# Reworked weight staging and layer-norm scheduling in the fused attention and ternary FFN kernel: abs-sum tile order, resident w3 tiles, residual spill, square-root placement

A Trainium2 kernel in raw Bass for eight cores, reviewed for correctness before it was run.

## The reference

~~~python
import numpy as np
import jax
import jax.numpy as jnp
def _softmax(x, axis=-1):
    return jax.nn.softmax(x, axis=axis)
def _gelu(x):
    return jax.nn.gelu(x, approximate=True)
def _silu(x):
    return jax.nn.silu(x)
def _sigmoid(x):
    return jax.nn.sigmoid(x)
def _layernorm(x, axis=-1, eps=1e-5):
    m = jnp.mean(x, axis=axis, keepdims=True)
    v = jnp.var(x, axis=axis, keepdims=True)
    return (x - m) / jnp.sqrt(v + eps)
def _scatter_add(tgt, idx, src, axis=0):
    return tgt.at[idx].add(src)
def _segment_sum(src, seg, n):
    return jax.ops.segment_sum(src, seg, n)
kernel_name = 'mk_seq_postln_d1_jaxref_2048_3f3499'
def setup_inputs(seed: int = 0):
    np.random.seed(seed)
    _w = jnp.asarray
    def _L0_attn_setup():
        import jax, jax.numpy as jnp
        import numpy as np
        B, S, E, H, G = (2, 2048, 2048, 16, 4)
        D = E // H
        key = jax.random.key(seed)
        ks = jax.random.split(key, 7)
        scale = 1.0 / np.sqrt(E)
        x = jax.random.normal(ks[0], (B, S, E), dtype=jnp.float32)
        Wq = jax.random.normal(ks[1], (H, E, D), dtype=jnp.float32) * scale
        bq = jax.random.normal(ks[2], (H, D), dtype=jnp.float32) * 0.02
        Wk = jax.random.normal(ks[3], (G, E, D), dtype=jnp.float32) * scale
        bk = jax.random.normal(ks[4], (G, D), dtype=jnp.float32) * 0.02
        Wv = jax.random.normal(ks[5], (G, E, D), dtype=jnp.float32) * scale
        bv = jax.random.normal(ks[6], (G, D), dtype=jnp.float32) * 0.02
        return {'x': x, 'Wq': Wq, 'bq': bq, 'Wk': Wk, 'bk': bk, 'Wv': Wv, 'bv': bv}
    _L0_attn_in = _L0_attn_setup()
    def _L0_ffn_setup():
        import jax, jax.numpy as jnp
        import numpy as np
        D_MODEL = 2048
        HIDDEN = int(2 * D_MODEL * 4 / 3)
        def ternary_quant(w):
            s = jnp.mean(jnp.abs(w))
            q = jnp.clip(jnp.round(w / s), -1.0, 1.0) * s
            return w + jax.lax.stop_gradient(q - w)
        key = jax.random.key(seed)
        k0, k1, k2, k3 = jax.random.split(key, 4)
        x = jax.random.normal(k0, (4, 4096, D_MODEL), dtype=jnp.float32)
        std_in = 1.0 / np.sqrt(D_MODEL)
        std_h = 1.0 / np.sqrt(HIDDEN)
        w1 = jax.random.uniform(k1, (HIDDEN, D_MODEL), jnp.float32, -std_in, std_in)
        w3 = jax.random.uniform(k2, (HIDDEN, D_MODEL), jnp.float32, -std_in, std_in)
        w2 = jax.random.uniform(k3, (D_MODEL, HIDDEN), jnp.float32, -std_h, std_h)
        return {'x': x, 'w1': w1, 'w3': w3, 'w2': w2}
    _L0_ffn_in = _L0_ffn_setup()
    _d = {
        "L0_attn_x": _L0_attn_in["x"],
        "L0_attn_Wq": _L0_attn_in["Wq"],
        "L0_attn_bq": _L0_attn_in["bq"],
        "L0_attn_Wk": _L0_attn_in["Wk"],
        "L0_attn_bk": _L0_attn_in["bk"],
        "L0_attn_Wv": _L0_attn_in["Wv"],
        "L0_attn_bv": _L0_attn_in["bv"],
        "L0_ffn_w1": _L0_ffn_in["w1"],
        "L0_ffn_w3": _L0_ffn_in["w3"],
        "L0_ffn_w2": _L0_ffn_in["w2"],
    }
    _x0 = _d["L0_attn_x"]
    _d["L0_attn_x"] = jax.random.normal(jax.random.fold_in(jax.random.key(seed), 1), (4, 2048, 2048), dtype=_x0.dtype)
    del _x0
    return _d
def reference(L0_attn_x, L0_attn_Wq, L0_attn_bq, L0_attn_Wk, L0_attn_bk, L0_attn_Wv, L0_attn_bv, L0_ffn_w1, L0_ffn_w3, L0_ffn_w2):
    def _L0_attn_ref(x, Wq, bq, Wk, bk, Wv, bv):
        import jax, jax.numpy as jnp
        import numpy as np
        B, S, E, H, G = (2, 2048, 2048, 16, 4)
        D = E // H
        h, e, d = Wq.shape
        g = Wk.shape[0]
        per = h // g
        s = x.shape[1]
        q = jnp.einsum('bse,hed->bhsd', x, Wq) + bq[None, :, None, :]
        kg = jnp.einsum('bse,ged->bgsd', x, Wk) + bk[None, :, None, :]
        vg = jnp.einsum('bse,ged->bgsd', x, Wv) + bv[None, :, None, :]
        k = jnp.repeat(kg, per, axis=1)
        v = jnp.repeat(vg, per, axis=1)
        scores = jnp.einsum('bhqd,bhkd->bhqk', q, k) * (1.0 / np.sqrt(d))
        causal = jnp.triu(jnp.ones((s, s), dtype=bool), k=1)
        scores = jnp.where(causal[None, None, :, :], -jnp.inf, scores)
        attn = jax.nn.softmax(scores, axis=-1)
        out = jnp.einsum('bhqk,bhkd->bhqd', attn, v)
        return out.transpose(0, 2, 1, 3).reshape(x.shape[0], s, h * d)
    def _L0_ffn_ref(x, w1, w3, w2):
        import jax, jax.numpy as jnp
        import numpy as np
        D_MODEL = 2048
        HIDDEN = int(2 * D_MODEL * 4 / 3)
        def ternary_quant(w):
            s = jnp.mean(jnp.abs(w))
            q = jnp.clip(jnp.round(w / s), -1.0, 1.0) * s
            return w + jax.lax.stop_gradient(q - w)
        w1q = ternary_quant(w1)
        w3q = ternary_quant(w3)
        w2q = ternary_quant(w2)
        h1 = jnp.einsum('bsd,hd->bsh', x, w1q)
        h3 = jnp.einsum('bsd,hd->bsh', x, w3q)
        g = jax.nn.silu(h1) * h3
        return jnp.einsum('bsh,dh->bsd', g, w2q)
    x = L0_attn_x
    x = _layernorm(x + _L0_attn_ref(x, L0_attn_Wq, L0_attn_bq, L0_attn_Wk, L0_attn_bk, L0_attn_Wv, L0_attn_bv), axis=-1)
    x = _layernorm(x + _L0_ffn_ref(x, L0_ffn_w1, L0_ffn_w3, L0_ffn_w2), axis=-1)
    return x
~~~

## The kernel before

This version passed the check below.

~~~python
import numpy as np
import ml_dtypes
import concourse.bass as bass
import concourse.mybir as mybir
from concourse.bass_utils import run_bass_kernel_spmd
F32 = mybir.dt.float32
BF16 = mybir.dt.bfloat16
AF = mybir.ActivationFunctionType
ALU = mybir.AluOpType
AX = mybir.AxisListType
BB, SS, EE, HH, GG, DD = 4, 2048, 2048, 16, 4, 128
HID, HIDP, NHC, NEC = 5461, 5504, 43, 16
NW2 = 44
CSM = float(np.float32(1.0 / np.sqrt(128.0)))
WCNT = float(np.float32(0.5 / (HID * EE)))
NF = 10
LAG = 2
C_ONE, C_BQ, C_BK, C_OTH, C_EPS = 0, 128, 144, 148, 156
CF = 160
R0, R1, R2, R3, RC = 0, 32768, 98304, 157952, 198912
UNITS = [[(b, 0)] for b in range(8)] + [[(8, 0), (9, 512)], [(10, 0), (11, 512)],
                                        [(12, 0), (13, 256), (14, 512), (15, 640)]]
NU = len(UNITS)
def _own(v, s):
    return 2 * s + (s & 1) if v == 0 else 2 * s + 1 - (s & 1)
class Prog:
    ENG = ("pe", "act", "dve", "pool", "sp")
    def __init__(self, nc):
        self.nc = nc
        self.sem = {}
        self.cnt = {}
        self.seen = {e: {} for e in self.ENG}
        self.todo = {e: [] for e in self.ENG}
        for e in ("pe", "act", "dve", "pool"):
            self.newsem(e)
    def newsem(self, name):
        self.sem[name] = self.nc.alloc_semaphore("s_" + name)
        self.cnt[name] = 0
    def wait(self, eng, after):
        for tok in after:
            if tok is None:
                continue
            name, val = tok
            if self.seen[eng].get(name, 0) < val:
                self.seen[eng][name] = val
                s = self.sem[name]
                self.todo[eng].append(lambda e, s=s, val=val: e.wait_ge(s, val))
    def put(self, eng, fn, after=(), sig=True):
        self.wait(eng, after)
        if not sig:
            self.todo[eng].append(fn)
            return None
        s = self.sem[eng]
        self.cnt[eng] += 1
        self.todo[eng].append(lambda e, fn=fn, s=s: fn(e).then_inc(s, 1))
        return (eng, self.cnt[eng])
    def dma(self, eng, out, in_, name, after=()):
        self.wait(eng, after)
        if name not in self.sem:
            self.newsem(name)
        s = self.sem[name]
        self.cnt[name] += 16
        self.todo[eng].append(lambda e, s=s: e.dma_start(out=out, in_=in_).then_inc(s, 16))
        return (name, self.cnt[name])
    def flush(self, blk):
        def run(eng):
            def body(e):
                for fn in self.todo[eng]:
                    fn(e)
            return body
        blk.sync(run("sp"))
        blk.gpsimd(run("pool"))
        blk.scalar(run("act"))
        blk.vector(run("dve"))
        blk.tensor(run("pe"))
def _build_nc():
    nc = bass.Bass("TRN2", target_bir_lowering=False)
    d_xT = nc.dram_tensor("xT", [4, 128, 8192], F32, kind="ExternalInput").ap()
    d_xq = nc.dram_tensor("xq", [8, 128, EE], F32, kind="ExternalInput").ap()
    d_wq = nc.dram_tensor("wq_sb", [HH, 128, 2048], F32, kind="ExternalInput").ap()
    d_wk = nc.dram_tensor("wk_sb", [GG, 128, 2048], F32, kind="ExternalInput").ap()
    d_wv = nc.dram_tensor("wv_sb", [128, 8192], F32, kind="ExternalInput").ap()
    d_w1 = nc.dram_tensor("w1_sb", [NHC, 128, 2048], F32, kind="ExternalInput").ap()
    d_w3 = nc.dram_tensor("w3_sb", [NHC, 128, 2048], F32, kind="ExternalInput").ap()
    d_w2 = nc.dram_tensor("w2_sb", [NW2, 128, 2048], F32, kind="ExternalInput").ap()
    d_cf = nc.dram_tensor("constf", [128, CF], F32, kind="ExternalInput").ap()
    d_bv = nc.dram_tensor("bvf", [128, 512], F32, kind="ExternalInput").ap()
    d_cb = nc.dram_tensor("constb", [128, 256], BF16, kind="ExternalInput").ap()
    d_out = nc.dram_tensor("out", [8, 128, EE], F32, kind="ExternalOutput").ap()
    d_sp = nc.dram_tensor("x1spill", [8, 128, EE], F32).ap()
    base = (nc.sbuf_base + 31) // 32 * 32
    def at(name, off, n, dt):
        return nc.alloc_sbuf_tensor_at(name, [128, n], dt, offset=base + off)
    X = [at("X%d" % c, (R0, R0 + 16384, R1, R1 + 16384)[c], 8192, BF16) for c in range(4)]
    WK = [at("WK%d" % g, R1 + 32768 + g * 4096, 2048, BF16) for g in range(GG)]
    WV = at("WV", R1 + 49152, 8192, BF16)
    XR = [at("XR%d" % s, R1 + s * 8192, 2048, F32) for s in range(8)]
    KT = [at("KT%d" % g, R2 + g * 4096, 2048, BF16) for g in range(GG)]
    VT = at("VT", R2 + 16384, 16 * 520, BF16)
    QT = [at("QT%d" % i, R2 + 33024 + i * 2048, 1024, BF16) for i in range(3)]
    WQ = [at("WQ%d" % i, R2 + 39168 + i * 4096, 2048, BF16) for i in range(3)]
    PT = [at("PT%d" % i, R2 + 51456 + i * 2048, 1024, BF16) for i in range(4)]
    BV = at("BV", R2 + 51456, 512, F32)
    ST = [at("ST%d" % i, R3 + i * 8192, 2048, F32) for i in range(5)]
    XB = [at("XB%d" % i, R2 + 35072 + i * 4096, 2048, BF16) for i in range(4)]
    XT = at("XT", R0, 16384, BF16)
    s_loc = list(range(8, 17)) + [26, 27, 28] + list(range(17, 25))
    g_loc = [25] + s_loc + list(range(8))
    SILF = [at("SILF%d" % i, R2 + s_loc[i] * 2048, 512, F32) for i in range(2 * NF)]
    G = [at("G%d" % i, R2 + g_loc[i] * 2048 if i < 29 else R1 + (i - 29) * 2048, 1024, BF16)
         for i in range(NHC)]
    QNE = [at("QNE%d" % i, R2 + i * 4096, 2048, BF16) for i in range(4)]
    QNL = [at("QNL%d" % i, R3 + 24576 + i * 4096, 2048, BF16) for i in range(4)]
    W2F = [at("W2F%d" % i, R1 + 28672 + i * 8192, 2048, F32) for i in range(3)]
    W2Q = [at("W2Q%d" % i, R1 + 28672 + 24576 + i * 4096, 2048, BF16) for i in range(3)]
    X2 = [at("X2_%d" % t, R0 + t * 8192 if t < 4 else R3 + (t - 4) * 8192, 2048, F32)
          for t in range(8)]
    CB = at("CB", RC, 256, BF16)
    CFT = at("CFT", RC + 1280, CF, F32)
    ACC = at("ACC", RC + 1920, 3 * 96, F32)
    SM = at("SM", RC + 3072, 256, F32)
    BNS = at("BNS", RC + 4096, 8 * 24, F32)
    RCA = at("RCA", RC + 4864, 128, F32)
    VO = at("VO", RC + 5376, 8 * 520, BF16)
    SIL = [at("SIL%d" % i, RC + 5376 + i * 2048, 512, F32) for i in range(2)]
    psum = nc.alloc_psum_tensor("ps", [128, 4096], F32)
    def bank(i, n=512, off=0):
        return psum[:, i * 512 + off:i * 512 + off + n]
    identb = CB[:, 0:128]
    tri = CB[:, 128:256]
    ones128 = CFT[:, C_ONE:C_ONE + 128]
    def col(t, i, n=1):
        return t[:, i:i + n]
    S_SUM, S_T, S_NT, S_NS = 0, 3, 6, 9
    S_MV, S_RSTD, S_NMR = 24, 48, 56
    S_MV2, S_RSTD2, S_NMR2, S_STD = 64, 80, 88, 96
    p = Prog(nc)
    put, dma = p.put, p.dma
    t_cf = dma("sp", CFT[:], d_cf, "cf")
    t_cb = dma("sp", CB[:], d_cb, "cb")
    t_bv = dma("sp", BV[:], d_bv, "bv")
    CHUNKS = (2, 3, 0, 1)
    t_wk, t_wv, t_x = [None] * GG, [None] * 2, [[None] * 4 for _ in range(4)]
    def load_x(c):
        for qu in range(4):
            t_x[c][qu] = dma("pool", X[c][:, qu * 2048:(qu + 1) * 2048],
                             d_xT[c][:, qu * 2048:(qu + 1) * 2048], "x%d%d" % (c, qu))
    t_wk[0] = dma("pool", WK[0][:], d_wk[0], "wk0")
    load_x(CHUNKS[0])
    for g in range(1, GG):
        t_wk[g] = dma("pool", WK[g][:], d_wk[g], "wk%d" % g)
    for hf in range(2):
        t_wv[hf] = dma("pool", WV[:, hf * 4096:(hf + 1) * 4096],
                       d_wv[:, hf * 4096:(hf + 1) * 4096], "wv%d" % hf)
    for c in CHUNKS[1:]:
        load_x(c)
    t_wq = [None] * HH
    q_done = [None] * HH
    def load_wq(h):
        t_wq[h] = dma("pool", WQ[h % 3][:], d_wq[h], "wq%d" % (h % 3),
                      [q_done[h - 3]] if h >= 3 else [])
    for h in range(3):
        load_wq(h)
    vt4 = VT[:].rearrange("p (k d) -> p k d", d=130)
    t_ones = put("dve", lambda e: e.memset(vt4[:, :, 128:129], 1.0))
    vo4 = VO[:].rearrange("p (k d) -> p k d", d=130)
    NAB = 2 * NHC
    WT = ([("w1", i) for i in range(NF)] + [("w3", i) for i in range(NF)]
          + [(w, i) for i in range(NF, NHC) for w in ("w1", "w3")])
    NWT = len(WT)
    PRE = 8
    EARLY = [4, 3, 3]
    LATE = [4, 2, 2, 3, 3, 3, 3]
    spq = [("a", j) for j in range(PRE + 48)]
    ja = PRE + 48
    for k in range(NF):
        spq.append(("w", k))
        n = (EARLY + LATE)[k]
        spq += [("a", j) for j in range(ja, ja + n)]
        ja += n
    assert ja == NAB
    NE = len(spq)
    spq += [("w", k) for k in range(NF, NWT)]
    sp_slot = [n % 5 if n < NE else (n - NE) % 3 for n in range(len(spq))]
    sp_at = [0]
    slot_free = [[] for _ in range(5)]
    t_ab, ab_slot = [None] * NAB, [None] * NAB
    t_wt, wt_slot = [None] * NWT, [None] * NWT
    def pump():
        while sp_at[0] < len(spq) and slot_free[sp_slot[sp_at[0]]] is not None:
            kind, i = spq[sp_at[0]]
            s = sp_slot[sp_at[0]]
            sp_at[0] += 1
            w, r = (("w1", i) if i < NHC else ("w3", i - NHC)) if kind == "a" else WT[i]
            t = dma("sp", ST[s][:], (d_w1 if w == "w1" else d_w3)[r], "st%d" % s,
                    slot_free[s] + (t_x[3] if kind == "a" and i == 0 else []))
            slot_free[s] = None
            if kind == "a":
                t_ab[i], ab_slot[i] = t, s
            else:
                t_wt[i], wt_slot[i] = t, s
    ab_done = [[], [], []]
    ab_col = [0, 0, 0]
    def abs_tile(eng, j, parts):
        s = ab_slot[j]
        which = 0 if j < NHC else 1
        n = 2048 // parts
        toks = []
        for k in range(parts):
            a = col(ACC, which * 96 + ab_col[which])
            ab_col[which] += 1
            b = ST[s][:, k * n:(k + 1) * n]
            if eng == "act":
                toks.append(put("act", lambda e, a=a, b=b: e.activation(b, b, AF.Abs, accum_out=a),
                                [t_ab[j]]))
            else:
                toks.append(put("dve", lambda e, a=a, b=b: e.tensor_reduce(
                    a, b, AX.X, ALU.add, apply_absolute_value=True), [t_ab[j]]))
            if k == parts - 1:
                slot_free[s] = toks
                ab_done[which] = ab_done[which] + toks
                pump()
            yield
    pump()
    ab_next = [0]
    def abs_go(eng, parts):
        j = ab_next[0]
        ab_next[0] += 1
        for _ in abs_tile(eng, j, parts):
            yield
    def drain(gen):
        for _ in gen:
            pass
    bfree = [[] for _ in range(8)]
    u = 0
    kv_done = []
    t_kend, t_vend = [None] * 4, [None] * 4
    for c in CHUNKS:
        for g in range(GG):
            b = u % 8
            u += 1
            p.wait("pe", bfree[b] + [t_wk[g]])
            for ec in range(NEC):
                t = put("pe", lambda e, b=b, g=g, c=c, ec=ec: e.matmul(
                    bank(b), WK[g][:, ec * 128:(ec + 1) * 128], X[c][:, ec * 512:(ec + 1) * 512],
                    start=(ec == 0), stop=(ec == NEC - 1)),
                    [t_x[c][ec // 4]], sig=(ec == NEC - 1))
            t_kend[c] = t
            t = put("dve", lambda e, b=b, g=g, c=c: e.tensor_scalar(
                KT[g][:, c * 512:(c + 1) * 512], bank(b), CFT[:, C_BK + g:C_BK + g + 1], CSM,
                ALU.add, ALU.mult), [t, t_cf])
            bfree[b] = [t]
        bs = [(u + tt) % 8 for tt in range(4)]
        u += 4
        t_pv = [None] * 4
        def v_mm(tt, ecs):
            b = bs[tt]
            for ec in ecs:
                t_pv[tt] = put("pe", lambda e, b=b, c=c, tt=tt, ec=ec: e.matmul(
                    bank(b), X[c][:, ec * 512 + tt * 128:ec * 512 + (tt + 1) * 128],
                    WV[:, ec * 512:(ec + 1) * 512],
                    start=(ec == 0), stop=(ec == NEC - 1)),
                    (bfree[b] if ec == 0 else []) + [t_wv[ec // 8]], sig=(ec == NEC - 1))
        def v_out(tt):
            kb = c * 4 + tt
            t = put("dve", lambda e, b=bs[tt], kb=kb: e.tensor_tensor(
                vt4[:, kb * 4:kb * 4 + 4, 0:128],
                bank(b).rearrange("p (g d) -> p g d", g=4),
                BV[:].rearrange("p (g d) -> p g d", g=4), ALU.add), [t_pv[tt], t_bv])
            bfree[bs[tt]] = [t]
            if kb >= 8:
                t = put("dve", lambda e, kb=kb: e.tensor_scalar(
                    vo4[:, (kb - 8) * 4:(kb - 7) * 4, 0:129], vt4[:, kb * 4:kb * 4 + 4, 0:129],
                    CFT[:, C_OTH + kb - 8:C_OTH + kb - 7], None, ALU.mult), [t, t_ones])
            return t
        if c == CHUNKS[0]:
            for tt in range(4):
                v_mm(tt, range(8))
            for tt in range(4):
                v_mm(tt, range(8, NEC))
        else:
            for tt in range(4):
                v_mm(tt, range(NEC))
        for tt in range(4):
            kv_done = [v_out(tt)]
        t_vend[c] = t_pv[3]
    for _ in range(PRE):
        drain(abs_go("act", 1))
    t_xr = [dma("pool", XR[s][:], d_xq[s], "xr%d" % s,
                [t_vend[3] if s < 4 else t_kend[1] if s < 6 else t_vend[1]]) for s in range(8)]
    q_ready = [[None, None] for _ in range(HH)]
    def q_mm(h, hf, ec, b):
        if ec == 0:
            p.wait("pe", bfree[b] + [t_wq[h]] + (q_free[h] if hf == 0 else []))
        t = put("pe", lambda e: e.matmul(
            bank(b), WQ[h % 3][:, ec * 128:(ec + 1) * 128], X[hf][:, ec * 512:(ec + 1) * 512],
            start=(ec == 0), stop=(ec == NEC - 1)), sig=(ec == NEC - 1))
        if ec == NEC - 1:
            q_pe[(h, hf)] = (t, b)
            if hf == 1:
                q_done[h] = t
    def q_evac(h, hf):
        t, b = q_pe[(h, hf)]
        t = put("dve", lambda e: e.tensor_scalar(
            QT[h % 3][:, hf * 512:(hf + 1) * 512], bank(b), CFT[:, C_BQ + h:C_BQ + h + 1], None,
            ALU.add), [t] + (q_free[h] if hf == 0 else []))
        bfree[b] = [t]
        q_ready[h][hf] = t
    q_pe = {}
    q_free = {h: [] for h in range(HH)}
    for hf in range(2):
        for ec in range(NEC):
            q_mm(0, hf, ec, 7 if hf else 3)
        q_evac(0, hf)
    load_wq(3)
    def o_bank(h, s):
        if h == HH - 1:
            return (4, 4, 4, 7, 5, 5, 6, 6)[s]
        return (4, 4, 4, 5, 5, 5, 6, 6)[s]
    def o_off(h, s):
        return 132 * (s - min(r for r in range(8) if o_bank(h, r) == o_bank(h, s)))
    def oslot(h, s, n=129):
        return bank(o_bank(h, s), n, o_off(h, s))
    O_END = {4: 5, 5: 9, 6: 10, 7: 7}
    NST = HH * NU
    t_sc, t_ex, t_mk, t_av = [None] * NST, [None] * NST, [None] * NST, [None] * NST
    t_orel = {b: list(bfree[b]) for b in (4, 5, 6)}
    t_oall = {}
    def blk_of(b):
        i, typ = divmod(b, 2)
        return i, i + 8 * typ, 1024 - 128 * i
    def scores(gi):
        h, u = divmod(gi, NU)
        s0 = (gi % 2) * 1024
        p.wait("pe", [t_ex[gi - 2]] if gi >= 2 else bfree[0] + bfree[1] + bfree[2] + bfree[3])
        p.wait("pe", q_ready[h] + kv_done)
        for b, off in UNITS[u]:
            i, kb, n = blk_of(b)
            for o in range(0, n, 512):
                m = min(512, n - o)
                last = (b, off) == UNITS[u][-1] and o + 512 >= n
                t = put("pe", lambda e, kb=kb, i=i, o=o, m=m, off=off: e.matmul(
                    psum[:, s0 + off + o:s0 + off + o + m], KT[h // 4][:, kb * 128:(kb + 1) * 128],
                    QT[h % 3][:, i * 128 + o:i * 128 + o + m], start=True, stop=True), sig=last)
        t_sc[gi] = t
    def exps(gi):
        h, u = divmod(gi, NU)
        s0 = (gi % 2) * 1024
        n = {8: 1024, 9: 384, 10: 768}.get(u, 1024 - 128 * (u // 2))
        if u == 9:
            dst = PT[gi % 4][:].rearrange("p (k n) -> p k n", n=512)[:, :, 0:n]
            src = psum[:, s0:s0 + 1024].rearrange("p (k n) -> p k n", n=512)[:, :, 0:n]
        else:
            dst, src = PT[gi % 4][:, 0:n], psum[:, s0:s0 + n]
        t_ex[gi] = put("act", lambda e: e.activation(dst, src, AF.Exp),
                       [t_sc[gi], t_av[gi - 4] if gi >= 4 else None])
    def mask(gi):
        h, u = divmod(gi, NU)
        for b, off in UNITS[u]:
            if b % 2 == 0:
                pt = PT[gi % 4][:, off:off + 128]
                t_mk[gi] = put("dve", lambda e, pt=pt: e.tensor_tensor(pt, pt, tri, ALU.mult),
                               [t_ex[gi], t_cb])
    def av(gi):
        h, u = divmod(gi, NU)
        p.wait("pe", [t_ex[gi]])
        todo = [(b, off, s) for b, off in UNITS[u] for s in range(b // 2 + 1, 8)]
        diag = sorted([(b, off, b // 2) for b, off in UNITS[u]], key=lambda d: 1 - d[0] % 2)
        opened = set()
        for n, (b, off, s) in enumerate(todo + diag):
            i, kb, _ = blk_of(b)
            ob = o_bank(h, s)
            first = b == 0 and ob not in opened
            opened.add(ob)
            waits = [t_mk[gi]] if s == i and b % 2 == 0 else []
            v4, k0 = (vo4, i * 4) if s == i and b % 2 else (vt4, kb * 4)
            if first:
                waits = waits + (t_orel[ob] if ob != 7 else bfree[7])
            t = put("pe", lambda e, s=s, off=off, i=i, v4=v4, k0=k0, first=first, n=n: e.matmul(
                oslot(h, s), PT[gi % 4][:, off + (s - i) * 128:off + (s - i + 1) * 128],
                v4[:, k0 + h // 4, 0:129], start=first, stop=(n == len(todo) + len(diag) - 1),
                skip_group_check=True), waits, sig=(n == len(todo) + len(diag) - 1))
        t_av[gi] = t
        for ob, ue in O_END.items():
            if ue == u:
                t_oall[(h, ob)] = t
        if u == NU - 1 and h + 3 < HH:
            q_free[h + 3] = [t]
    t_res = [None] * 8
    t_bn = {}
    def o_evac(h, ob):
        ss = [s for s in range(8) if o_bank(h, s) == ob]
        n = len(ss)
        sums = psum[:, ob * 512 + 128:ob * 512 + 128 + 132 * (n - 1) + 1:132]
        rc = col(RCA, h * 8 + ss[0], n)
        t = put("dve", lambda e: e.reciprocal(rc, sums), [t_oall[(h, ob)]])
        for s in ss:
            xs = XR[s][:, h * 128:(h + 1) * 128]
            t = put("dve", lambda e, s=s, xs=xs: e.scalar_tensor_tensor(
                xs, oslot(h, s, 128), col(RCA, h * 8 + s), xs, ALU.mult, ALU.add),
                [t, t_xr[s]])
            t_res[s] = t
        t_orel[ob] = [t]
        bfree[ob] = [t]
    def bnst(s, c):
        t_bn[(s, c)] = put("dve", lambda e: e.bn_stats(
            BNS[:, s * 24 + c * 6:s * 24 + c * 6 + 6], XR[s][:, c * 512:(c + 1) * 512]), [t_res[s]])
    QFILL = ({0: 3, 1: 4, 2: 3, 3: 3, 4: 3}, {6: 5, 7: 5, 8: 6})
    def scale_sum(which):
        a = ACC[:, which * 96:which * 96 + ab_col[which]]
        return put("dve", lambda e: e.reduce_sum(col(SM, S_SUM + which), a, AX.X), ab_done[which])
    def scale_mm(which, t, b):
        return put("pe", lambda e: e.matmul(bank(b, 1), ones128, col(SM, S_SUM + which),
                                            start=True, stop=True), bfree[b] + [t, t_cf])
    def scale_fin(which, t, b):
        put("dve", lambda e: e.tensor_scalar(col(SM, S_T + which), bank(b, 1), WCNT, None, ALU.mult),
            [t], sig=False)
        put("dve", lambda e: e.tensor_scalar(col(SM, S_NT + which), bank(b, 1), -WCNT, None,
                                             ALU.mult), sig=False)
        t = put("dve", lambda e: e.tensor_scalar(col(SM, S_NS + which), bank(b, 1), -2.0 * WCNT, None,
                                                 ALU.mult))
        bfree[b] = [t]
        t_scale[which] = t
    t_scale = [None] * 3
    qn_free = [[] for _ in range(8)]
    t_qn = [None] * NWT
    def qn_at(k):
        return k % 4 if k < NF else 4 + (k - NF) % 4
    def qn(k):
        return (QNE + QNL)[qn_at(k)]
    def ternary(dst, src, which, after):
        t = put("dve", lambda e: e.tensor_scalar(dst, src, col(SM, S_T + which), None, ALU.is_gt),
                after)
        return put("dve", lambda e: e.scalar_tensor_tensor(
            dst, src, col(SM, S_NT + which), dst, ALU.is_lt, ALU.subtract), [t])
    def quant(k):
        which = 0 if WT[k][0] == "w1" else 1
        s = wt_slot[k]
        if k < 4:
            qn_free[k] = [t_sc[NU * 4 * (k + 1) - 1]]
        if k == NF:
            qn_free[4:8] = [slot_free[3], slot_free[3], slot_free[4], slot_free[4]]
        toks = []
        for hf in range(2):
            toks.append(ternary(qn(k)[:, hf * 1024:(hf + 1) * 1024],
                                ST[s][:, hf * 1024:(hf + 1) * 1024], which,
                                qn_free[qn_at(k)] + [t_wt[k], t_scale[which]]))
            if hf == 1:
                slot_free[s] = toks
                t_qn[k] = toks
                pump()
            yield
    def act_steps(h):
        return (1, 4, 6) if h < 12 else (1, 4, 6, 8)
    def dve_steps(h):
        return (2, 3, 4, 6, 8) if h < 14 else (2, 3, 6, 8)
    act_bg, dve_bg = [], []
    def step(lst, eng):
        while True:
            if not lst:
                lst.append(abs_go(eng, 2))
            try:
                next(lst[0])
                return
            except StopIteration:
                lst.pop(0)
    def ln_stats(ss):
        for s in ss:
            bnst(s, 3)
        for s in ss:
            t_var[s] = put("dve", lambda e, s=s: e.bn_aggr(
                col(SM, S_MV + 2 * s, 2),
                BNS[:, s * 24:(s + 1) * 24].rearrange("p (c k) -> p c k", k=6)), [t_bn[(s, 3)]])
    def ln_scale(mv0, rstd0, nmr0, s, n, after):
        mv = SM[:, mv0 + 2 * s:mv0 + 2 * (s + n)].rearrange("p (s k) -> p s k", k=2)
        sd, rs, nm = [SM[:, c0 + s:c0 + s + n].rearrange("p (s k) -> p s k", k=1)
                      for c0 in (S_STD, rstd0, nmr0)]
        t = put("act", lambda e: e.activation(sd, mv[:, :, 1:2], AF.Sqrt, bias=col(CFT, C_EPS)),
                after + [t_cf])
        t = put("dve", lambda e: e.reciprocal(rs, sd), [t])
        return put("dve", lambda e: e.scalar_tensor_tensor(
            nm, mv[:, :, 0:1], -1.0, rs, ALU.mult, ALU.mult), [t])
    t_var = [None] * 8
    t_nm = [None] * 8
    t_tr, t_xb = [[None, None] for _ in range(8)], [None] * 8
    t_xt = [[None, None] for _ in range(8)]
    def ln_bf(eng, s):
        after = [t_nm[s], t_av[NST - 1], t_tr[s - 4][1] if s >= 4 else None]
        if eng == "act":
            t_xb[s] = put("act", lambda e: e.activation(
                XB[s % 4][:], XR[s][:], AF.Identity, bias=col(SM, S_NMR + s),
                scale=col(SM, S_RSTD + s)), after)
        else:
            t_xb[s] = put("dve", lambda e: e.tensor_scalar(
                XB[s % 4][:], XR[s][:], col(SM, S_MV + 2 * s), col(SM, S_RSTD + s),
                ALU.subtract, ALU.mult), after)
    TRB = [(0, 1), (4, 7), (2, 3), (0, 1), (0, 1), (2, 3), (0, 1), (2, 3)]
    def ln_tr(s):
        for hf in range(2):
            b = TRB[s][hf]
            pb = bank(b).bitcast(BF16)
            p.wait("pe", bfree[b] + [t_xb[s], t_cb])
            for k_ in range(8):
                ec = hf * 8 + k_
                t = put("pe", lambda e, pb=pb, k_=k_, ec=ec: e.transpose(
                    pb[:, k_ * 128:(k_ + 1) * 128], XB[s % 4][:, ec * 128:(ec + 1) * 128], identb),
                    sig=(k_ == 7))
            t_tr[s][hf] = t
    xt3 = XT[:].rearrange("p (c t) -> p c t", t=1024)
    def ln_out(s):
        for hf in range(2):
            b = TRB[s][hf]
            pb = bank(b).bitcast(BF16).rearrange("p (c t) -> p c t", t=128)
            dst = xt3[:, hf * 8:hf * 8 + 8, s * 128:(s + 1) * 128]
            if hf == 0:
                t = put("dve", lambda e, pb=pb, dst=dst: e.tensor_copy(dst, pb), [t_tr[s][hf]])
            else:
                t = put("act", lambda e, pb=pb, dst=dst: e.activation(dst, pb, AF.Copy), [t_tr[s][hf]])
            bfree[b] = [t]
            t_xt[s][hf] = t
    for gi in range(NST + LAG):
        h, u = divmod(gi, NU)
        last = h == HH - 1
        if gi < NST:
            scores(gi)
        if gi >= LAG:
            av(gi - LAG)
        if gi < NST and not last:
            if h == 11 and u == 0:
                scale_fin(0, scale_mm(0, scale_sum(0), 7), 7)
            for hf in range(2):
                e0 = sum(v for k_, v in QFILL[hf].items() if k_ < u)
                for ec in range(e0, e0 + QFILL[hf].get(u, 0)):
                    q_mm(h + 1, hf, ec, 7)
        if gi < NST:
            exps(gi)
            if u in act_steps(h) and not last:
                step(act_bg, "act")
        if NU <= gi < NST and u < 2:
            o_evac(h - 1, 5 + u)
        if gi < NST:
            if not last and u == 5:
                q_evac(h + 1, 0)
            if not last and u == 9:
                q_evac(h + 1, 1)
                if h + 4 < HH:
                    load_wq(h + 4)
            mask(gi)
            if u == 7:
                o_evac(h, 4)
            if not last:
                if h >= 4 and u in (5, 10):
                    bnst((h % 4) * 2 + u // 10, h // 4 - 1)
                if u in dve_steps(h):
                    if h >= 12 and u == 2:
                        dve_bg.append(quant(h - 12))
                    step(dve_bg, "dve")
            elif u == 0:
                bnst(6, 2)
                bnst(7, 2)
            elif u == 8:
                ln_stats((0, 1, 2))
            elif u == 9:
                o_evac(h, 7)
            elif u == 10:
                ln_stats((3,))
        if gi == NST - 1:
            while dve_bg:
                try:
                    next(dve_bg[0])
                except StopIteration:
                    dve_bg.pop(0)
            for b in range(4):
                bfree[b] = [t_ex[NST - 2 + b // 2]]
    o_evac(HH - 1, 5)
    t = ln_scale(S_MV, S_RSTD, S_NMR, 0, 4, t_var[0:4])
    t_nm[0:4] = [t] * 4
    for s in range(2):
        ln_bf("dve", s)
        ln_bf("act", s + 2)
    o_evac(HH - 1, 6)
    for s in range(4):
        ln_tr(s)
        ln_out(s)
    for _ in range(2):
        drain(abs_go("act", 1))
    ln_stats((4, 5, 6, 7))
    t = ln_scale(S_MV, S_RSTD, S_NMR, 4, 4, t_var[4:8])
    t_nm[4:8] = [t] * 4
    un = [5]
    t_h1, t_h3, t_sil, t_g = {}, {}, {}, {}
    WK_OF = {WT[k]: k for k in range(NWT)}
    def unit(w, hc, hf):
        k = WK_OF[(w, hc)]
        b = un[0] % 8
        un[0] += 1
        p.wait("pe", bfree[b] + t_qn[k] + [x for s in range(4) for x in t_xt[hf * 4 + s]])
        for ec in range(NEC):
            t = put("pe", lambda e, ec=ec: e.matmul(
                bank(b), qn(k)[:, ec * 128:(ec + 1) * 128],
                XT[:, ec * 1024 + hf * 512:ec * 1024 + (hf + 1) * 512],
                start=(ec == 0), stop=(ec == NEC - 1)), sig=(ec == NEC - 1))
        if hf == 1:
            qn_free[qn_at(k)] = [t]
        (t_h1 if w == "w1" else t_h3)[(hc, hf)] = (t, b)
    def sil_of(hc, hf):
        return SILF[2 * hc + hf] if hc < NF else SIL[hf]
    def silu(hc, hf):
        t, b = t_h1[(hc, hf)]
        t = put("act", lambda e: e.activation(sil_of(hc, hf)[:], bank(b), AF.Silu,
                                              scale=col(SM, S_NS)),
                [t, t_scale[0], t_g[(hc - 1, hf)] if hc > NF else None])
        bfree[b] = [t]
        t_sil[(hc, hf)] = t
    def gate(hc, hf):
        t, b = t_h3[(hc, hf)]
        waits = [t, t_sil[(hc, hf)]] + (t_spl if hc == 29 else [])
        t = put("dve", lambda e: e.scalar_tensor_tensor(
            G[hc][:, hf * 512:(hf + 1) * 512], bank(b), col(SM, S_NS + 1), sil_of(hc, hf)[:],
            ALU.mult, ALU.mult), waits)
        bfree[b] = [t]
        t_g[(hc, hf)] = t
    unit("w1", 0, 0)
    unit("w1", 1, 0)
    ln_bf("act", 4)
    ln_bf("act", 5)
    ln_bf("dve", 6)
    ln_bf("dve", 7)
    ln_tr(4)
    ln_tr(5)
    ln_out(4)
    ln_out(5)
    unit("w1", 2, 0)
    ln_tr(6)
    ln_tr(7)
    ln_out(6)
    ln_out(7)
    for k in range(3):
        silu(k, 0)
    for k in range(3):
        unit("w1", k, 1)
        silu(k, 1)
    for k in range(3, NF):
        drain(quant(k))
        for _ in range(LATE[k - 3] - (2 if k == 3 else 0)):
            drain(abs_go("act", 1))
        for hf in range(2):
            unit("w1", k, hf)
            silu(k, hf)
    assert ab_next[0] == NAB
    t_spl = [dma("pool", d_sp[s], XR[s][:], "spl%d" % s, [t_res[s], t_ab[NAB - 1]])
             for s in range(8)]
    b = un[0] % 8
    un[0] += 1
    scale_fin(1, scale_mm(1, scale_sum(1), b), b)
    drain(quant(NF))
    drain(quant(NF + 1))
    t_w2a = [None] * NW2
    w2_free = [[t_spl[s] for s in range(3, 8)] for _ in range(3)]
    w2_n = [0]
    def w2_cols(j):
        return 2048 if j % 11 != 10 else 1536
    def load_w2a(j):
        s, n = w2_n[0] % 3, w2_cols(j)
        w2_n[0] += 1
        t_w2a[j] = (dma("pool", W2F[s][:, 0:n], d_w2[j][:, 0:n], "w2f%d" % s, w2_free[s]), s)
        w2_free[s] = None
    def abs_w2(j):
        (t, s), n = t_w2a[j], w2_cols(j)
        a, bb = ACC[:, 192 + j:193 + j], W2F[s][:, 0:n]
        t = put("act", lambda e: e.activation(bb, bb, AF.Abs, accum_out=a), [t])
        w2_free[s] = [t]
        ab_done[2] = [t]
        ab_col[2] += 1
    t_w2l = [None] * NW2
    def load_w2(j):
        s, n = w2_n[0] % 3, w2_cols(j)
        w2_n[0] += 1
        t_w2l[j] = (dma("pool", W2F[s][:, 0:n], d_w2[j][:, 0:n], "w2f%d" % s, w2_free[s]), s)
        w2_free[s] = None
    w2q_free = [[] for _ in range(3)]
    t_w2q = [None] * NW2
    def quant_w2(j):
        (t, s), n = t_w2l[j], w2_cols(j)
        q = j % 3
        toks = []
        for lo in range(0, n, 1024):
            hi = min(n, lo + 1024)
            toks.append(ternary(W2Q[q][:, lo:hi], W2F[s][:, lo:hi], 2,
                                w2q_free[q] + [t, t_scale[2]]))
        w2_free[s] = toks
        t_w2q[j] = toks
        if j + 3 < NW2:
            load_w2(j + 3)
    for j in range(3):
        load_w2a(j)
    w2a = [0]
    S2_HC = 37
    for hc in range(NHC):
        if hc >= 1:
            for hf in range(2):
                gate(hc - 1, hf)
        if hc >= NF:
            for hf in range(2):
                unit("w1", hc, hf)
                silu(hc, hf)
        for hf in range(2):
            unit("w3", hc, hf)
        if hc < NF:
            drain(quant(NF + hc + 2))
        elif hc + 1 < NHC:
            for w in ("w1", "w3"):
                drain(quant(WK_OF[(w, hc + 1)]))
        if hc >= 5:
            for _ in range(2 if hc % 2 else 1):
                if w2a[0] < NW2:
                    abs_w2(w2a[0])
                    if w2a[0] + 3 < NW2:
                        load_w2a(w2a[0] + 3)
                    w2a[0] += 1
        if hc == S2_HC:
            b = un[0] % 8
            un[0] += 1
            scale_fin(2, scale_mm(2, scale_sum(2), b), b)
            for j in range(3):
                load_w2(j)
        if hc in (S2_HC + 1, S2_HC + 2, S2_HC + 3):
            quant_w2(hc - S2_HC - 1)
    for hf in range(2):
        gate(NHC - 1, hf)
    t_fa = t_h3[(NHC - 1, 1)][0]
    t_gl = [t_g[(NHC - 1, 0)], t_g[(NHC - 1, 1)]]
    t_x1 = []
    for t in range(8):
        tok = dma("sp" if t % 2 else "pool", X2[t][:], d_sp[t], "x1r%d" % t, [t_fa] + t_gl + [t_spl[t]])
        t_x1.append(put("act", lambda e, t=t: e.activation(
            X2[t][:], X2[t][:], AF.Identity, bias=col(SM, S_NMR + t), scale=col(SM, S_RSTD + t)),
            [tok]))
    t_bank = [None] * 8
    def mm2(c, grp, hl, t):
        j = c * 11 + grp
        hc = grp * 4 + hl
        return put("pe", lambda e: e.matmul(
            bank(t), G[hc][:, t * 128:(t + 1) * 128], W2Q[j % 3][:, hl * 512:(hl + 1) * 512],
            start=(hc == 0), stop=(hc == NHC - 1)),
            (bfree[t] if hc == 0 else []) + t_w2q[j], sig=True)
    def x2_evac(c, t):
        xs = X2[t][:, c * 512:(c + 1) * 512]
        tok = put("dve", lambda e: e.scalar_tensor_tensor(
            xs, bank(t), col(SM, S_NS + 2), xs, ALU.mult, ALU.add), [t_bank[t], t_x1[t]])
        bfree[t] = [tok]
        return put("dve", lambda e: e.bn_stats(
            BNS[:, t * 24 + c * 6:t * 24 + c * 6 + 6], xs), [tok])
    def grp_hcs(grp):
        return 4 if grp < 10 else 3
    t_stats, out_t = [None] * 8, []
    def ln2(t):
        tok = put("dve", lambda e: e.bn_aggr(
            col(SM, S_MV2 + 2 * t, 2),
            BNS[:, t * 24:(t + 1) * 24].rearrange("p (c k) -> p c k", k=6)), [t_stats[t]])
        tok = ln_scale(S_MV2, S_RSTD2, S_NMR2, t, 1, [tok])
        for lo, hi in ((0, 2048),) if t < 7 else ((0, 1024), (1024, 2048)):
            xs = X2[t][:, lo:hi]
            if lo:
                to = put("dve", lambda e, xs=xs: e.tensor_scalar(
                    xs, xs, col(SM, S_MV2 + 2 * t), col(SM, S_RSTD2 + t), ALU.subtract, ALU.mult),
                    [tok])
            else:
                to = put("act", lambda e, xs=xs: e.activation(
                    xs, xs, AF.Identity, bias=col(SM, S_NMR2 + t), scale=col(SM, S_RSTD2 + t)), [tok])
            out_t.append(dma("sp", d_out[t][:, lo:hi], xs, "out", [to]))
    for c in range(4):
        tail = 8 if c == 3 else 9
        for grp in range(tail):
            for hl in range(4):
                for t in range(8):
                    tok = mm2(c, grp, hl, t)
            w2q_free[(c * 11 + grp) % 3] = [tok]
            if c * 11 + grp + 3 < NW2:
                quant_w2(c * 11 + grp + 3)
        for t in range(8):
            for grp in range(tail, 11):
                for hl in range(grp_hcs(grp)):
                    tok = mm2(c, grp, hl, t)
            t_bank[t] = tok
        for grp in range(tail, 11):
            w2q_free[(c * 11 + grp) % 3] = [tok]
        for t in range(8):
            t_stats[t] = x2_evac(c, t)
            if c == 3:
                ln2(t)
        for grp in range(tail, 11):
            if c * 11 + grp + 3 < NW2:
                quant_w2(c * 11 + grp + 3)
    p.wait("sp", [out_t[-1]])
    with nc.Block() as blk:
        p.flush(blk)
    return nc
def _host_shared(Wq, bq, Wk, bk, Wv, bv, w1, w3, w2):
    f32 = np.float32
    wq_sb = np.ascontiguousarray(
        Wq.reshape(HH, NEC, 128, DD).transpose(0, 2, 1, 3).reshape(HH, 128, 2048), dtype=f32)
    wk_sb = np.ascontiguousarray(
        Wk.reshape(GG, NEC, 128, DD).transpose(0, 2, 1, 3).reshape(GG, 128, 2048), dtype=f32)
    wv_cat = np.concatenate([Wv[g] for g in range(GG)], axis=1)
    wv_sb = np.ascontiguousarray(
        wv_cat.reshape(NEC, 128, 512).transpose(1, 0, 2).reshape(128, 8192), dtype=f32)
    def up(w):
        t = np.zeros((EE, HIDP), dtype=f32)
        t[:, :HID] = w.T
        return np.ascontiguousarray(
            t.reshape(NEC, 128, NHC, 128).transpose(2, 1, 0, 3).reshape(NHC, 128, 2048), dtype=f32)
    t = np.zeros((NW2 * 128, EE), dtype=f32)
    t[:HID, :] = w2.T
    w2_sb = np.ascontiguousarray(
        t.reshape(11, 4, 128, 4, 512).transpose(3, 0, 2, 1, 4).reshape(NW2, 128, 2048), dtype=f32)
    constf = np.zeros((128, CF), dtype=f32)
    constf[:, C_ONE:C_ONE + 128] = 1.0
    constf[:, C_BQ:C_BQ + HH] = bq.T
    constf[:, C_BK:C_BK + GG] = bk.T
    constf[:, C_EPS] = 1e-5
    bvf = np.ascontiguousarray(np.broadcast_to(
        np.concatenate([bv[g] for g in range(GG)]).reshape(1, 512), (128, 512)), dtype=f32)
    constb = np.zeros((128, 256), dtype=ml_dtypes.bfloat16)
    constb[:, 0:128] = np.eye(128, dtype=f32).astype(ml_dtypes.bfloat16)
    constb[:, 128:256] = np.triu(np.ones((128, 128), dtype=f32)).astype(ml_dtypes.bfloat16)
    return dict(wq_sb=wq_sb, wk_sb=wk_sb, wv_sb=wv_sb, w1_sb=up(w1), w3_sb=up(w3), w2_sb=w2_sb,
                constb=constb, bvf=bvf), constf
def kernel(L0_attn_x, L0_attn_Wq, L0_attn_bq, L0_attn_Wk, L0_attn_bk,
           L0_attn_Wv, L0_attn_bv, L0_ffn_w1, L0_ffn_w3, L0_ffn_w2):
    x = np.asarray(L0_attn_x, dtype=np.float32)
    shared, constf = _host_shared(
        np.asarray(L0_attn_Wq, dtype=np.float32),
        np.asarray(L0_attn_bq, dtype=np.float32),
        np.asarray(L0_attn_Wk, dtype=np.float32),
        np.asarray(L0_attn_bk, dtype=np.float32),
        np.asarray(L0_attn_Wv, dtype=np.float32),
        np.asarray(L0_attn_bv, dtype=np.float32),
        np.asarray(L0_ffn_w1, dtype=np.float32),
        np.asarray(L0_ffn_w3, dtype=np.float32),
        np.asarray(L0_ffn_w2, dtype=np.float32))
    in_maps = []
    rows_per_core = []
    for c in range(8):
        b, v = divmod(c, 2)
        own = np.concatenate([np.arange(_own(v, s) * 128, (_own(v, s) + 1) * 128) for s in range(8)])
        oth = np.concatenate([np.arange(_own(1 - v, s) * 128, (_own(1 - v, s) + 1) * 128)
                              for s in range(8)])
        rows_per_core.append((b, own))
        xb = x[b]
        m = dict(shared)
        xp = xb[np.concatenate([own, oth])]
        m["xT"] = np.ascontiguousarray(
            xp.reshape(4, 512, NEC, 128).transpose(0, 3, 2, 1).reshape(4, 128, 8192))
        m["xq"] = np.ascontiguousarray(xb[own].reshape(8, 128, EE))
        cf = constf.copy()
        for s in range(8):
            cf[:, C_OTH + s] = 1.0 if _own(1 - v, s) < _own(v, s) else 0.0
        m["constf"] = cf
        in_maps.append(m)
    nc = _build_nc()
    res = run_bass_kernel_spmd(nc, in_maps, core_ids=list(range(8)))
    y = np.empty((BB, SS, EE), dtype=np.float32)
    for c in range(8):
        b, rows = rows_per_core[c]
        y[b][rows] = res.results[c]["out"].reshape(1024, EE)
    return y
~~~

## The change

The last five w3 tiles of the abs-sum pass stay in their staging slots after being summed, so the ternary quantiser reads them there and five 1 MiB reloads disappear. To leave them intact they are summed on the Vector engine, and their quantised forms go to the early QNE buffers. The residual rows are spilled to DRAM as soon as the last head's output is added, instead of after the whole abs pass. The last head also takes some abs work, the Sqrt table is touched early, and the final layer norm splits its square root from its output step so neighbouring row tiles overlap.

~~~diff
--- before.py
+++ after.py
@@ -164,14 +164,17 @@
     vt4 = VT[:].rearrange("p (k d) -> p k d", d=130)
     t_ones = put("dve", lambda e: e.memset(vt4[:, :, 128:129], 1.0))
     vo4 = VO[:].rearrange("p (k d) -> p k d", d=130)
     NAB = 2 * NHC
+    KEEP = 5
+    ab_tile = ([("w1", i) for i in range(NHC)] + [("w3", i) for i in range(KEEP, NHC)]
+               + [("w3", i) for i in range(KEEP)])
     WT = ([("w1", i) for i in range(NF)] + [("w3", i) for i in range(NF)]
           + [(w, i) for i in range(NF, NHC) for w in ("w1", "w3")])
     NWT = len(WT)
     PRE = 8
-    EARLY = [4, 3, 3]
-    LATE = [4, 2, 2, 3, 3, 3, 3]
+    EARLY = [4, 3, 5]
+    LATE = [4, 2, 2, 2, 2, 1, 5]
     spq = [("a", j) for j in range(PRE + 48)]
     ja = PRE + 48
     for k in range(NF):
         spq.append(("w", k))
@@ -179,9 +182,9 @@
         spq += [("a", j) for j in range(ja, ja + n)]
         ja += n
     assert ja == NAB
     NE = len(spq)
-    spq += [("w", k) for k in range(NF, NWT)]
+    spq += [("w", k) for k in range(NF + KEEP, NWT)]
     sp_slot = [n % 5 if n < NE else (n - NE) % 3 for n in range(len(spq))]
     sp_at = [0]
     slot_free = [[] for _ in range(5)]
     t_ab, ab_slot = [None] * NAB, [None] * NAB
@@ -190,14 +193,17 @@
         while sp_at[0] < len(spq) and slot_free[sp_slot[sp_at[0]]] is not None:
             kind, i = spq[sp_at[0]]
             s = sp_slot[sp_at[0]]
             sp_at[0] += 1
-            w, r = (("w1", i) if i < NHC else ("w3", i - NHC)) if kind == "a" else WT[i]
+            w, r = ab_tile[i] if kind == "a" else WT[i]
             t = dma("sp", ST[s][:], (d_w1 if w == "w1" else d_w3)[r], "st%d" % s,
                     slot_free[s] + (t_x[3] if kind == "a" and i == 0 else []))
             slot_free[s] = None
             if kind == "a":
                 t_ab[i], ab_slot[i] = t, s
+                if i >= NAB - KEEP:
+                    k = NF + i - (NAB - KEEP)
+                    t_wt[k], wt_slot[k] = t, s
             else:
                 t_wt[i], wt_slot[i] = t, s
     ab_done = [[], [], []]
     ab_col = [0, 0, 0]
@@ -216,11 +222,12 @@
             else:
                 toks.append(put("dve", lambda e, a=a, b=b: e.tensor_reduce(
                     a, b, AX.X, ALU.add, apply_absolute_value=True), [t_ab[j]]))
             if k == parts - 1:
-                slot_free[s] = toks
                 ab_done[which] = ab_done[which] + toks
-                pump()
+                if j < NAB - KEEP:
+                    slot_free[s] = toks
+                    pump()
             yield
     pump()
     ab_next = [0]
     def abs_go(eng, parts):
@@ -385,9 +392,9 @@
             if ue == u:
                 t_oall[(h, ob)] = t
         if u == NU - 1 and h + 3 < HH:
             q_free[h + 3] = [t]
-    t_res = [None] * 8
+    t_res, t_spl = [None] * 8, [None] * 8
     t_bn = {}
     def o_evac(h, ob):
         ss = [s for s in range(8) if o_bank(h, s) == ob]
         n = len(ss)
@@ -401,8 +408,11 @@
                 [t, t_xr[s]])
             t_res[s] = t
         t_orel[ob] = [t]
         bfree[ob] = [t]
+        if h == HH - 1:
+            for s in ss:
+                t_spl[s] = dma("pool", d_sp[s], XR[s][:], "spl%d" % s, [t])
     def bnst(s, c):
         t_bn[(s, c)] = put("dve", lambda e: e.bn_stats(
             BNS[:, s * 24 + c * 6:s * 24 + c * 6 + 6], XR[s][:, c * 512:(c + 1) * 512]), [t_res[s]])
     QFILL = ({0: 3, 1: 4, 2: 3, 3: 3, 4: 3}, {6: 5, 7: 5, 8: 6})
@@ -424,9 +434,9 @@
     t_scale = [None] * 3
     qn_free = [[] for _ in range(8)]
     t_qn = [None] * NWT
     def qn_at(k):
-        return k % 4 if k < NF else 4 + (k - NF) % 4
+        return k % 4 if k < NF + KEEP else 4 + (k - NF - KEEP) % 4
     def qn(k):
         return (QNE + QNL)[qn_at(k)]
     def ternary(dst, src, which, after):
         t = put("dve", lambda e: e.tensor_scalar(dst, src, col(SM, S_T + which), None, ALU.is_gt),
@@ -437,9 +447,9 @@
         which = 0 if WT[k][0] == "w1" else 1
         s = wt_slot[k]
         if k < 4:
             qn_free[k] = [t_sc[NU * 4 * (k + 1) - 1]]
-        if k == NF:
+        if k == NF + KEEP:
             qn_free[4:8] = [slot_free[3], slot_free[3], slot_free[4], slot_free[4]]
         toks = []
         for hf in range(2):
             toks.append(ternary(qn(k)[:, hf * 1024:(hf + 1) * 1024],
@@ -450,11 +460,11 @@
                 t_qn[k] = toks
                 pump()
             yield
     def act_steps(h):
-        return (1, 4, 6) if h < 12 else (1, 4, 6, 8)
+        return (1, 4, 6) if h < 12 else (1, 4, 6, 8) if h < 15 else (2, 4)
     def dve_steps(h):
-        return (2, 3, 4, 6, 8) if h < 14 else (2, 3, 6, 8)
+        return (2, 3, 4, 6, 8) if h < 14 else (2, 3, 6, 8) if h < 15 else (4, 5)
     act_bg, dve_bg = [], []
     def step(lst, eng):
         while True:
             if not lst:
@@ -470,17 +480,22 @@
         for s in ss:
             t_var[s] = put("dve", lambda e, s=s: e.bn_aggr(
                 col(SM, S_MV + 2 * s, 2),
                 BNS[:, s * 24:(s + 1) * 24].rearrange("p (c k) -> p c k", k=6)), [t_bn[(s, 3)]])
-    def ln_scale(mv0, rstd0, nmr0, s, n, after):
+    def ln_sqrt(mv0, s, n, after):
+        mv = SM[:, mv0 + 2 * s:mv0 + 2 * (s + n)].rearrange("p (s k) -> p s k", k=2)
+        sd = SM[:, S_STD + s:S_STD + s + n].rearrange("p (s k) -> p s k", k=1)
+        return put("act", lambda e: e.activation(sd, mv[:, :, 1:2], AF.Sqrt, bias=col(CFT, C_EPS)),
+                   after + [t_cf])
+    def ln_rstd(mv0, rstd0, nmr0, s, n, t):
         mv = SM[:, mv0 + 2 * s:mv0 + 2 * (s + n)].rearrange("p (s k) -> p s k", k=2)
         sd, rs, nm = [SM[:, c0 + s:c0 + s + n].rearrange("p (s k) -> p s k", k=1)
                       for c0 in (S_STD, rstd0, nmr0)]
-        t = put("act", lambda e: e.activation(sd, mv[:, :, 1:2], AF.Sqrt, bias=col(CFT, C_EPS)),
-                after + [t_cf])
         t = put("dve", lambda e: e.reciprocal(rs, sd), [t])
         return put("dve", lambda e: e.scalar_tensor_tensor(
             nm, mv[:, :, 0:1], -1.0, rs, ALU.mult, ALU.mult), [t])
+    def ln_scale(s):
+        return ln_rstd(S_MV, S_RSTD, S_NMR, s, 4, ln_sqrt(S_MV, s, 4, t_var[s:s + 4]))
     t_var = [None] * 8
     t_nm = [None] * 8
     t_tr, t_xb = [[None, None] for _ in range(8)], [None] * 8
     t_xt = [[None, None] for _ in range(8)]
@@ -533,9 +548,9 @@
                 for ec in range(e0, e0 + QFILL[hf].get(u, 0)):
                     q_mm(h + 1, hf, ec, 7)
         if gi < NST:
             exps(gi)
-            if u in act_steps(h) and not last:
+            if u in act_steps(h):
                 step(act_bg, "act")
         if NU <= gi < NST and u < 2:
             o_evac(h - 1, 5 + u)
         if gi < NST:
@@ -554,11 +569,12 @@
                 if u in dve_steps(h):
                     if h >= 12 and u == 2:
                         dve_bg.append(quant(h - 12))
                     step(dve_bg, "dve")
-            elif u == 0:
-                bnst(6, 2)
-                bnst(7, 2)
+            elif u in (2, 3):
+                bnst(4 + u, 2)
+            elif u in dve_steps(h):
+                step(dve_bg, "dve")
             elif u == 8:
                 ln_stats((0, 1, 2))
             elif u == 9:
                 o_evac(h, 7)
@@ -571,10 +587,11 @@
                 except StopIteration:
                     dve_bg.pop(0)
             for b in range(4):
                 bfree[b] = [t_ex[NST - 2 + b // 2]]
+    put("act", lambda e: e.activation(col(SM, S_STD), col(CFT, C_EPS), AF.Sqrt), [t_cf])
     o_evac(HH - 1, 5)
-    t = ln_scale(S_MV, S_RSTD, S_NMR, 0, 4, t_var[0:4])
+    t = ln_scale(0)
     t_nm[0:4] = [t] * 4
     for s in range(2):
         ln_bf("dve", s)
         ln_bf("act", s + 2)
@@ -584,9 +601,9 @@
         ln_out(s)
     for _ in range(2):
         drain(abs_go("act", 1))
     ln_stats((4, 5, 6, 7))
-    t = ln_scale(S_MV, S_RSTD, S_NMR, 4, 4, t_var[4:8])
+    t = ln_scale(4)
     t_nm[4:8] = [t] * 4
     un = [5]
     t_h1, t_h3, t_sil, t_g = {}, {}, {}, {}
     WK_OF = {WT[k]: k for k in range(NWT)}
@@ -634,23 +651,24 @@
     ln_tr(6)
     ln_tr(7)
     ln_out(6)
     ln_out(7)
+    for _ in range(LATE[0] - 2):
+        drain(abs_go("act", 1))
     for k in range(3):
         silu(k, 0)
     for k in range(3):
         unit("w1", k, 1)
         silu(k, 1)
     for k in range(3, NF):
         drain(quant(k))
-        for _ in range(LATE[k - 3] - (2 if k == 3 else 0)):
-            drain(abs_go("act", 1))
+        if k > 3:
+            for _ in range(LATE[k - 3]):
+                drain(abs_go("act" if ab_next[0] < NAB - KEEP else "dve", 1))
         for hf in range(2):
             unit("w1", k, hf)
             silu(k, hf)
     assert ab_next[0] == NAB
-    t_spl = [dma("pool", d_sp[s], XR[s][:], "spl%d" % s, [t_res[s], t_ab[NAB - 1]])
-             for s in range(8)]
     b = un[0] % 8
     un[0] += 1
     scale_fin(1, scale_mm(1, scale_sum(1), b), b)
     drain(quant(NF))
@@ -752,14 +770,16 @@
         return put("dve", lambda e: e.bn_stats(
             BNS[:, t * 24 + c * 6:t * 24 + c * 6 + 6], xs), [tok])
     def grp_hcs(grp):
         return 4 if grp < 10 else 3
-    t_stats, out_t = [None] * 8, []
-    def ln2(t):
+    t_stats, t_std, out_t = [None] * 8, [None] * 8, []
+    def ln2_stats(t):
         tok = put("dve", lambda e: e.bn_aggr(
             col(SM, S_MV2 + 2 * t, 2),
             BNS[:, t * 24:(t + 1) * 24].rearrange("p (c k) -> p c k", k=6)), [t_stats[t]])
-        tok = ln_scale(S_MV2, S_RSTD2, S_NMR2, t, 1, [tok])
+        t_std[t] = ln_sqrt(S_MV2, t, 1, [tok])
+    def ln2_out(t):
+        tok = ln_rstd(S_MV2, S_RSTD2, S_NMR2, t, 1, t_std[t])
         for lo, hi in ((0, 2048),) if t < 7 else ((0, 1024), (1024, 2048)):
             xs = X2[t][:, lo:hi]
             if lo:
                 to = put("dve", lambda e, xs=xs: e.tensor_scalar(
@@ -787,9 +807,13 @@
             w2q_free[(c * 11 + grp) % 3] = [tok]
         for t in range(8):
             t_stats[t] = x2_evac(c, t)
             if c == 3:
-                ln2(t)
+                ln2_stats(t)
+                if t:
+                    ln2_out(t - 1)
+        if c == 3:
+            ln2_out(7)
         for grp in range(tail, 11):
             if c * 11 + grp + 3 < NW2:
                 quant_w2(c * 11 + grp + 3)
     p.wait("sp", [out_t[-1]])
~~~

## The check

The check is the build for the chip, then a run in the instruction-level simulator with its race detector on. The run must end, and the outputs must be finite and agree with the reference within bounds. The ways it can end:

A. it passes
B. a data race: two accesses to the same memory (SBUF, PSUM or DRAM) that nothing orders, a PSUM bank conflict among them
C. a semaphore race: a wait that different increments can meet, or an increment or clear that is not ordered with a wait and can change what the wait sees
D. deadlock or hang: instructions wait on each other for ever, whether the build finds the cycle, the simulator stops, or the run times out
E. NaN or inf turns up in an output or on the way
F. wrong values: finite, but they differ from the reference by more than the check allows
G. a read of memory that was never written or still holds another tile's data, or an access out of bounds
H. the build refuses the kernel: no space, an operand or instruction that the hardware rules do not allow, or a check of the builder such as low-precision accumulation
I. the chip stops the program with an error

## The review, before the run

**Staging ring.** `EARLY` sums to 12 and `LATE` to 18, so 56+12+18 = 86 = `NAB`, and `NE` = 96. Head 15 adds two ACT and two DVE half-tile steps, giving 25+35 = 60 background tiles, which matches 48+12. w3..w9 sit at n = 71, 76, 79, 82, 85, 88, 90. The four `LATE[0]` tiles (n = 72..75) are loaded before `quant(3)`, because entries up to 70 are already consumed. The kept tiles 81..85 sit at n = 91..95, in slots 1, 2, 3, 4, 0. Every `ab_slot` and `wt_slot` is set before use. Safe.

**Kept tiles.** `ab_tile[81+i]` and `WT[10+i]` are both ("w3", i). ACT's Abs overwrites its input, but the selector switches to "dve" at `ab_next` = 81, and `tensor_reduce` leaves the tile intact. ACC needs 68 columns of 96 for w3. Safe.

**Slot release.** n = 96 needs slot 0, which `quant(14)` frees at hc = 2. Slots 1 and 2 were freed by `quant(10)` and `quant(11)`. `quant(15)` runs at hc = 3. No build-time gap or cyclic wait found.

**QN buffers.** k = 10..14 use QNE slots 2, 3, 0, 1, 2. `quant(14)` follows `unit("w3", 0)`, which released slot 2. QNL overlays ST3 and ST4, and at k = 15 `qn_free[4:8]` takes the tokens of `quant(12)` and `quant(13)`. G[21] reuses QNE long after k = 14. Safe.

**Final layer norm.** `t_std[t]` carries the ACT token into `ln_rstd`, columns differ per t, and `ln2_out(7)` is issued. The dummy Sqrt writes SM column 96 before ACT's real one: same engine, in order, no reader between. Low risk.

**Residual spill: least trusted.** Formerly each spill waited `[t_res[s], t_ab[NAB - 1]]`. That second token looks like a scheduling hint, but it did more. The last abs load was issued by SP after waits on ACT abs tiles and DVE quants that follow every `ln_bf`. Completion of a spill therefore implied that the engines had finished reading XR. Now the spill is `dma("pool", d_sp[s], XR[s][:], "spl%d" % s, [t])`, where `t` is only the DVE residual add.

The next users of those bytes still trust the spill alone: `w2_free = [[t_spl[s] for s in range(3, 8)] for _ in range(3)]`. W2F starts at R1+28672 and covers 24576 bytes:
- W2F[0] = R1+28672..36864, overlapping the upper half of XR[3] and the lower half of XR[4].
- W2F[1] = R1+36864..45056, overlapping XR[4] and XR[5].
- W2F[2] = R1+45056..53248, overlapping XR[5] and XR[6].

After the spills, the Pool queue's next instructions are `load_w2a(0..2)`. Their position late in the Python source does not delay them: Pool waits on nothing but `t_spl[3..7]`. Those spills depend on DVE only up to `o_evac(HH - 1, 6)`.

Still to come, or unordered, at that point:
- `ln_bf("act", 3)` reads XR[3] on ACT.
- `ln_stats((4, 5, 6, 7))` runs bn_stats over the last 512 columns of XR[4..7] on DVE.
- `ln_bf` for 4 and 5 (ACT) and 6 and 7 (DVE) reads the full rows.

No semaphore runs from any of these to Pool. A DMA write to SBUF is unordered with engine reads of the same bytes. The window is real in time too: before the later `ln_bf` calls come transposes, PSUM copies and two ACT abs tiles' worth of scheduling, both of them ahead of `ln_stats`. The w2 loads can land there and corrupt the normalised input, but the race detector should report the missing order first.

Other reuse of XR is covered. `gate(29)` waits `t_spl` and PE tokens that follow the transposes. W2Q is written only after abs_w2 on ACT and the second w2 load. The reload from `d_sp` waits `t_spl[t]`.

Chances: A 4%, B 90%, C 1%, D 1%, E 0.5%, F 2%, G 0.5%, H 0.5%, I 0.5%.

Forecast: B

## The result

The version failed with a data race.

~~~text
RaceCondition: Single-core race (core 0)
WRITE(SM_174) without proper synchronization with prior op WRITE(SM_174) which is Activation instruction #235, but this WRITE is only synchronized with Activation instructions through #234.
Prior Instruction I-1436 : ACT Activation out=[dt.float32@SM_174_set+96:[[256, 128], [1, 1]]] in=[dt.float32@CFT_172_set+156:[[160, 128], [1, 1]], 0, 1, 0] func=ActivationFunctionType.Sqrt  update:S[s_act]++1
Current Instruction I-1441 : ACT Activation out=[dt.float32@SM_174_set+96:[[256, 128], [1, 4]]] in=[dt.float32@SM_174_set+25:[[256, 128], [2, 4]], dt.float32@CFT_172_set+156:[[160, 128], [1, 1]], 1, 0] func=ActivationFunctionType.Sqrt  update:S[s_act]++1
~~~

## The repair

A later version passed the same check. Against the failing version:

~~~diff
--- before.py
+++ after.py
@@ -588,7 +588,7 @@
                     dve_bg.pop(0)
             for b in range(4):
                 bfree[b] = [t_ex[NST - 2 + b // 2]]
-    put("act", lambda e: e.activation(col(SM, S_STD), col(CFT, C_EPS), AF.Sqrt), [t_cf])
+    put("act", lambda e: e.activation(col(SM, 120), col(CFT, C_EPS), AF.Sqrt), [t_cf])
     o_evac(HH - 1, 5)
     t = ln_scale(0)
     t_nm[0:4] = [t] * 4
@@ -674,7 +674,8 @@
     drain(quant(NF))
     drain(quant(NF + 1))
     t_w2a = [None] * NW2
-    w2_free = [[t_spl[s] for s in range(3, 8)] for _ in range(3)]
+    w2_free = [[x for s in range(3, 8) for x in (t_spl[s], t_xb[s])] + [t_ab[NAB - 1]]
+               for _ in range(3)]
     w2_n = [0]
     def w2_cols(j):
         return 2048 if j % 11 != 10 else 1536
~~~

## Which parts matter

Each of these was run through the same check:

- only the part of the repair at lines 591 to 591 (from `put("act", lambda e: e.activation(col(SM, S_STD), col(CFT, C_EPS), AF.`) of the failing version: failed with a data race ("RaceCondition: Single-core race (core 0) / WRITE(W2F0_157) without proper synchronization with prior op READ(XR3_55) which is Activation instruction #238, but this WRITE is only synchronized with Activation instructions through #236. The current op is SDMA packets on SWDGE queue 0 (qPoolDynamic) engines 0,1,2,3,4,5,6,7,8,9,10,11,12,13,14,15 (#54 on engine 0). / Prior Instruction I-1445 : ACT Activation out=[dt.bfloat16@XB3_84_set:[[2048, 128], [1, 2048]]] in=[dt.float32@XR3_55_set:[[2048, 128], [1, 2048]], dt.float32@SM_174_set+59:[[256, 128], [1, 1]], d")
- only the part of the repair at lines 677 to 677 (from `w2_free = [[t_spl[s] for s in range(3, 8)] for _ in range(3)]`) of the failing version: failed with a data race, as before

## Why

The reported race comes from one new line, a Sqrt whose result nothing reads:

`put("act", lambda e: e.activation(col(SM, S_STD), col(CFT, C_EPS), AF.Sqrt), [t_cf])`

`S_STD` is 96, so it writes column 96 of `SM`. Next on ACT is `ln_scale(0)`, whose `ln_sqrt` writes `SM[:, S_STD + s:S_STD + s + n]` with s = 0 and n = 4, which is columns 96 to 99. Both write column 96. These are the two outputs in the message: `SM_174_set+96` with `[1, 1]`, then the same start with `[1, 4]`.

The count agrees. ACT has 8 abs tiles from `PRE`, 176 `exps`, and 36 + 12 + 2 = 50 background steps from `act_steps`, which makes 234. The throwaway Sqrt is #235. The real one waits on `t_var[0:4]` and `t_cf`. `t_var[3]` is a DVE token issued after `mask` of the last unit, and that mask waited on the last `exps`, #234. So the real Sqrt knows ACT through #234. The token that `put` returned for #235 is dropped, so no wait of the real Sqrt covers it. The detector did not accept program order on ACT as ordering these two writes.

A second race sits behind the first. The spill now waits only on the DVE residual add, and the w2 loads wait only on the spills: `w2_free = [[t_spl[s] for s in range(3, 8)] for _ in range(3)]`. `W2F0` covers the upper half of `XR3`, which `ln_bf("act", 3)` still reads. With only line 591 repaired, the check failed on exactly that pair. ACT runs the real Sqrt as #236, `ln_bf` for tile 2 as #237 and for tile 3 as #238. The tool names #238 and says Pool is ordered through #236. That ordering is indirect: the last spills follow DVE work that comes after the `reciprocal` waiting on #236.

The repair has two parts, and the runs show both are needed. Line 591 alone leaves the `W2F0` race. Line 677 alone fails "as before".

Moving the throwaway output to column 120 cures the first race: the standard deviations end at column 103, no other code shown uses column 120, and the two writes no longer share bytes. Adding `t_xb[s]` for s = 3 to 7 addresses the second, because Pool then waits for the ACT and DVE reads in `ln_bf`. The `bn_stats` reads of `XR4` to `XR7` come earlier in that chain, since `ln_bf` waits on `t_nm`.

The added `t_ab[NAB - 1]` was not run separately, so whether `t_xb` alone would pass is not settled by a run. The kept w3 tiles, QNE indices, step counts and split final norm are unchanged in the passing version and have no part in either race.

## On a chip

For the reported pair the evidence does not settle harm: the Trainium skill's "TensorE: Matmul & The Clock Gate" says the ScalarE queue is strict FIFO, but nothing shown says that two unsynchronised ACT writes land in order; if the throwaway one landed last, row tile 0 would get a standard deviation of sqrt(1e-5). The second race can do real harm, because the Trainium skill's "Trainium Architecture — The Big Picture" calls unsynchronised concurrent access to one memory a real hazard, and the code lets a w2 load overwrite XR rows that ACT and DVE have yet to read.

## The review in hindsight

The letter was right, but the review missed the race that the tool reported first. It looked straight at it and closed it with: "The dummy Sqrt writes SM column 96 before ACT's real one: same engine, in order, no reader between. Low risk." It assumed that order within one engine's queue is enough for two writes, and did not check that against the kernel.

The DVE code shows the opposite habit, in pairs where the second instruction also reads what the first wrote. `ternary` passes the token of its first DVE write to its second DVE write of the same `dst`, and `ln_rstd` passes the `reciprocal` token to the next DVE instruction. The new `put("act", ...)` is the only one of these whose returned token is thrown away while the next instruction on that engine writes the same column. The wait list of `ln_sqrt`, `after + [t_cf]`, holds no ACT token.

The forecast rested on the other place, the spill and `w2_free`. That analysis holds: the run with only line 591 repaired failed on `W2F0` against the ACT read of `XR3`, the first reader the review listed. It was a real second fault, not the first to be reported.

## What to carry to other kernels

In a kernel with hand-written semaphores, an activation added only for its side effect, as here, still writes its output somewhere: give that output SBUF bytes nothing else uses, or check that waits or an explicit drain order it against every other read and write of those bytes, even on the same engine. When a wait is dropped from a transfer, list everything that token had ordered indirectly, and check every later reuse of the source bytes against all their readers. One race report can hide another, so continue the search after the first is explained.
